# A change to a kernel

A Trainium2 kernel in raw Bass for eight cores. Each change is traced through the code before it is run; then its result is given, and at the end why.

## The inputs

The reference program's inputs, by name, type and shape, before any split over the cores:

~~~text
x: float32 [32, 128, 128]
ctx_1024: float32 [32, 120, 128]
itok_BxS2_0_2047: int32 [32, 120]
mask_SxS2_ik1: int32 [128, 120]
mask_1x1xSxS2_ik0: int32 [1, 1, 128, 120]
L0_xattn_Wq: float32 [128, 128]
L0_xattn_bq: float32 [128]
L0_xattn_Wk: float32 [128, 128]
L0_xattn_bk: float32 [128]
L0_xattn_Wv: float32 [128, 128]
L0_xattn_bv: float32 [128]
L0_xattn_Wp: float32 [128, 128]
L0_xattn_bp: float32 [128]
L0_ffn_fast_b: float32 [16, 16]
L0_ffn_w_fc: float32 [512, 128]
L0_ffn_w_proj: float32 [128, 512]
L0_ffn_u: float32 [512, 16]
L0_ffn_v: float32 [16, 128]
L0_ffn_gate: float32 []
L1_xattn_Wq: float32 [128, 128]
L1_xattn_Wk: float32 [128, 128]
L1_xattn_Wv: float32 [128, 128]
L1_ffn_Wg: float32 [128, 8]
L1_ffn_gamma: float32 [8, 128]
L1_ffn_beta: float32 [8, 128]
L1_ffn_W1: float32 [8, 128, 512]
L1_ffn_b1: float32 [8, 512]
L1_ffn_W2: float32 [8, 512, 128]
L1_ffn_b2: float32 [8, 128]
L2_xattn_Wq: float32 [8, 8]
L2_xattn_Wk: float32 [8, 8]
L2_xattn_Wv: float32 [8, 8]
L2_xattn_Wo: float32 [128, 128]
L2_xattn_bo: float32 [128]
L2_ffn_norm_g: float32 [128]
L2_ffn_norm_b: float32 [128]
L2_ffn_slot_g: float32 [128]
L2_ffn_slot_b: float32 [128]
L2_ffn_scale: float32 [1]
L2_ffn_slot_embeds: float32 [16, 64, 128]
L2_ffn_Wg: float32 [16, 128, 256]
L2_ffn_bg: float32 [16, 256]
L2_ffn_Wu: float32 [16, 128, 256]
L2_ffn_bu: float32 [16, 256]
L2_ffn_Wd: float32 [16, 256, 128]
L2_ffn_bd: float32 [16, 128]
L3_xattn_Wq: float32 [128, 128]
L3_xattn_bq: float32 [128]
L3_xattn_Wk: float32 [128, 128]
L3_xattn_bk: float32 [128]
L3_xattn_Wv: float32 [128, 128]
L3_xattn_bv: float32 [128]
L3_xattn_Wo: float32 [128, 128]
L3_xattn_bo: float32 [128]
L3_ffn_scale: float32 [128]
L3_ffn_centroids: float32 [8, 128]
L3_ffn_up_w: float32 [8, 128, 512]
L3_ffn_down_w: float32 [8, 256, 128]
~~~

## The kernel

This version passes the check below. Parts that the changes do not touch are left out, as marked.

~~~python
from contextlib import ExitStack
import numpy as np
import concourse.bass as bass
from concourse import mybir
F32 = mybir.dt.float32
BF16 = mybir.dt.bfloat16
F16 = mybir.dt.float16
I32 = mybir.dt.int32
ALU = mybir.AluOpType
ACT = mybir.ActivationFunctionType
AX = mybir.AxisListType
NCORES = 8
# ... lines 13 to 15 left out
T = NB * N
H, HD = 16, 8
E1, F1 = 8, 512
E2, SL2, F2 = 16, 64, 256
NS = E2 * SL2
E3, F3 = 8, 256
# ... lines 22 to 25 left out
BLK = 32
# ... lines 27 to 38 left out
EARLY, N_EARLY = columns(wk0=D, wv0=D, wq0=D, wp0=D, idn=128, bd=D)
KEEP, N_KEEP = columns(rank=E1, selh=H, sel=E1, v1=D, wg1=E1, gamma=E1, beta=E1, b2=E1, b1=4 * E1, norm_g=1,
                       norm_b=1, slot_g=1, slot_b=1, scale3=1, bd=E2, cent=E3, bgu=4 * E2, bq3=1, bk3=1)
MID, N_MID = columns(fc=F0, pj=F0, q1=D, k1=D, o2=D, slots=NS // 128 * D)
LATE, N_LATE = columns(q3=D, k3=D, v3=D, o3=D)
TINY, N_TINY = columns(fbt=R0, v=D, ut=F0, q8=HD, k8=HD, v8=HD, e8=D)
ROWS = ("L0_xattn_bq", "L0_xattn_bk", "L0_xattn_bv", "L0_xattn_bp", "L2_xattn_bo", "L3_xattn_bv", "L3_xattn_bo")
PER = {}
def per(stage, **counts):
    for name, n in counts.items():
        PER[f"{stage}_{name}"] = n
# ... lines 50 to 61 left out
per("m3", xx=1, xpt=3, ds_ps=1, top=7, oh_ps=1, oht=1, mk_ps=E3, xm=E3, up_ps=2 * E3,
    silu=2 * E3, sg=2 * E3, hm=2 * E3, high=2 * E3, low=2 * E3, dn_ps=2 * E3, yt=1, y_ps=1, out=1, stored=1)
RUN = dict(a2=dict(at=0), a3=dict(at=1), m1=dict(mn=0, my=0), m2=dict(mn=1), m3=dict(mn=2, my=1))
CHUNK, PIECE = 2048, 512
# ... lines 66 to 77 stand in the diff
    first = sum(n for step, n in counts.items() if step < (e, c))
    return range(min(first, PIECES), min(first + counts.get((e, c), 0), PIECES))
M3LAG = 3
# ... lines 81 to 85 left out
M3N = 11 + 4 * E3 + 2 * M3LAG + 1
def turn(stage):
    def v(name, k):
        return PER[name] * RUN.get(stage, {}).get(name[:2], 0) + k
    return v
def build(nc, t, out):
    ctx = ExitStack()
    with ctx:
# ... lines 94 to 97 left out
        sem = semaphores("", PER)
        loaded = semaphores("loaded_", ("x", "ct", "early", "rows", "c", "keep", "mid", "tiny", "mask", "late", "select",
                                        "w1", "w2", "bounce0", "bounce1"))
        made = semaphores("made_by_", PREP)
        chain = semaphores("chain_", ("vector", "pool"))
        def by(name):
            return made[next(engine for engine, names in PREP.items() if name in names)]
        def ready(name, k=1):
            engine, names = next((engine, names) for engine, names in PREP.items() if name in names)
            return made[engine], [n for n, x in enumerate(names, 1) if x == name][k - 1]
        W1 = sb("W1", [D, E1, F1])
# ... lines 109 to 116 left out
        SET = sb("SET", [D, NS])
# ... lines 118 to 122 left out
        EAR = sb("EAR", [128, N_EARLY])
# ... lines 124 to 133 left out
        def vec(name, k=0, n=1):
            at, _ = KEEP[name]
            return KEP[:, at + k:at + k + n]
# ... lines 137 to 139 left out
        IDN = early("idn")
# ... lines 141 to 147 left out
        CSQ = sb("CSQ", [D, E3])
        SGB = sb("SGB", [D, 2])
        IDB = sb("IDB", [128, 128], BF16)
        ONE = sb("ONE", [128, 128])
# ... lines 152 to 167 left out
        AQT = sb("AQT", [128, NB, D])
# ... lines 169 to 181 left out
        def aa(at, n, *shape):
            return part(AA, at, n, shape)
        QK = aa(0, 1024, 2, NB, D)
        VV = aa(1024, NB * (D + 1), NB, D + 1)
        KVM = aa(1600, NB * 144, NB, 144)
        QKM = aa(2240, 128)
        QKS = aa(2368, 128)
# ... lines 189 to 194 stand in the diff
        PTT = aa(3584, 512, NB, N)
        V1 = aa(4096, 512, NB, D)
        SQT = aa(2048, 512, NB, N)
        NM1 = aa(4608, NB)
        SM1 = aa(4616, NB)
        RM1 = aa(4624, NB)
        MH = sb("MH", [128, NB, D])
        MHT = sb("MHT", [128, NB, D])
        CWT = sb("CWT", [2 * E1, T], F16)
# ... lines 204 to 211 left out
        YT = aa(0, 512)
        ACC = ma(6656, 512, NB, N)
        SLS = ma(0, 4096).bitcast(F16).rearrange("p (e a n) -> p e a n", e=E2, a=2)
# ... lines 215 to 272 left out
        def tiny(name, rows=R0):
            at, n = TINY[name]
            return TIN[0:rows, at:at + n]
        ABS = SET[:, :].rearrange("p (a f) -> p a f", a=2)
# ... lines 277 to 289 left out
        def bank(k, lo=0, hi=512, rows=128):
            return PS[0:rows, k, lo:hi]
# ... lines 292 to 298 left out
        def _(pool):
# ... lines 300 to 311 left out
            pool.memset(VV[:, :, D:D + 1], 1.0).then_inc(by("ones"), 1)
            a1 = turn("a1")
            pool.wait_ge(*ready("ones"))
            rstd(a1, "a1", 0)
            pool.wait_ge(loaded["rows"], 16)
# ... lines 317 to 319 left out
            def split(stage, src):
                high, low = (VA[stage][:, :, :, at:at + HD].rearrange("p b h d -> p (b h) d") for at in (0, HD + 1))
                src = src.rearrange("p b (h d) -> p (b h) d", h=H)
                made = f"va{stage[1]}"
                pool.tensor_copy(high, src).then_inc(by(made), 1)
                pool.wait_ge(*ready(made, 1))
                pool.tensor_tensor(low, src, high, ALU.subtract).then_inc(by(made), 1)
            pool.wait_ge(loaded["ct"], 16)
            pool.wait_ge(*ready("k2h"))
            pool.tensor_tensor(KHL["a2"][:, 1, :], CT[:, :, :].rearrange("p b n -> p (b n)"), KHL["a2"][:, 0, :],
                               ALU.subtract).then_inc(by("k2l"), 1)
            pool.wait_ge(loaded["c"], 16)
            split("a2", C[:, :, :])
            own = [0]
            def step(ins):
# ... lines 335 to 340 stand in the diff
            step(pool.tensor_tensor(half, half, w, ALU.subtract))
            step(pool.tensor_tensor(half, half, w, ALU.add))
            pool.tensor_tensor(WPJ[:, :, :].rearrange("p c d -> p (c d)"), half, scale, ALU.mult).then_inc(by("wpj"), 1)
            rstd(a1, "a1", 1)
            pool.wait_ge(*ready("slot_mv"))
            pool.tensor_tensor(SRS, SRS, EXPO[:, :], ALU.pow).then_inc(by("slot_rs"), 1)
            pool.wait_ge(*ready("slot_rs"))
            for k in range(8):
                last = pool.tensor_scalar(SE[:, k, :], SE[:, k, :], SMV[:, k, 0:1], SRS[:, k:k + 1], ALU.subtract, ALU.mult)
            last.then_inc(by("slot_xn"), 1)
            rstd(a1, "a1", 2)
            pool.wait_ge(loaded["w1"], 16)
            pool.wait_ge(loaded["keep"], 16)
            def gain(k):
                for e in range(E1 // 2 * k, E1 // 2 * k + E1 // 2):
                    last = pool.tensor_scalar(W1G[:, e % (E1 // 2), :], W1[:, e, :], vec("gamma", e), WS, ALU.mult, ALU.mult)
                last.then_inc(by("w1g"), 1)
# ... lines 358 to 360 left out
            def attention(stage, bias):
                v = turn(stage)
# ... lines 363 to 366 left out
                for u in range(UNITS - LAST):
# ... lines 368 to 370 left out
                    pool.tensor_tensor(ETL[u % 3][0:S2], ET[u % 2][0:S2], ETH[u % 3][0:S2], ALU.subtract).then_inc(sem["at_etl"], 1)
# ... lines 372 to 380 left out
            def m2():
                v = turn("m2")
                rstd(v, "mn")
                for s in range(M2N):
# ... lines 385 to 391 left out
                    if j == 0 and 0 <= k < 8:
                        pool.wait_ge(sem["m2_high"], v("m2_high", k + 1))
                        dst = SLS[:, 2 * k:2 * k + 2, :, :]
                        pool.tensor_tensor(dst[:, :, 1, :], SLT[k % 2], dst[:, :, 0, :], ALU.subtract).then_inc(sem["m2_low"], 1)
                    e, j = divmod(s - M2E, 3)
                    n = 2 * e + j - 1
                    if j < 2 and 0 <= n < 2 * E2:
                        pool.wait_ge(sem["m2_high"], v("m2_high", 8 + n + 1))
                        dst = HTS[n // 2 % 2][:, n % 2, :, :]
                        pool.tensor_tensor(dst[:, 1, :], HT[n // 2 % 2][:, n % 2, :], dst[:, 0, :], ALU.subtract).then_inc(sem["m2_low"], 1)
            def m3():
                v = turn("m3")
                rstd(v, "mn")
                for s in range(M3N):
# ... lines 406 to 410 left out
                    if j == 0 and 0 <= n < 2 * E3:
                        pool.wait_ge(sem["m3_high"], v("m3_high", n + 1))
                        pool.tensor_tensor(HMS[n % 4][:, 1, :], HM[n % 2], HMS[n % 4][:, 0, :], ALU.subtract).then_inc(sem["m3_low"], 1)
# ... lines 414 to 419 left out
        def _(act):
            def copy(dst, src, name):
                act.activation(dst, src, ACT.Copy).then_inc(sem[name], 1)
            def wait(name, k=1):
                act.wait_ge(sem["a1_" + name], k)
            act.dma_start(CT[:, :, :], t["ct"]).then_inc(loaded["ct"], 16)
            act.wait_ge(loaded["ct"], 16)
            act.activation(KHL["a2"][:, 0, :], CT[:, :, :].rearrange("p b n -> p (b n)"), ACT.Copy).then_inc(by("k2h"), 1)
# ... lines 428 to 432 left out
            act.wait_ge(*ready("ones"))
            act.wait_ge(*ready("tiny_ps"))
            act.activation(FBV, bank(6, 0, D, R0), ACT.Copy).then_inc(by("fbv"), 1)
            act.activation(A8X, bank(6, 128, 128 + HD, HD), ACT.Copy).then_inc(by("a8x"), 1)
            act.wait_ge(loaded["mid"], 16)
            act.activation(ABS.rearrange("p a f -> p (a f)"), RAW[:, 0:2 * F0], ACT.Abs).then_inc(by("abs"), 1)
            wait("q", 3)
            act.activation(QK[:, 0, :, :], QK[:, 0, :, :], ACT.Exp).then_inc(sem["a1_exp"], 1)
            act.wait_ge(*ready("a1w_ps"))
            act.activation(A1[:, :], bank(7, 0, 128), ACT.Copy).then_inc(by("a1w"), 1)
            act.wait_ge(*ready("scales"))
            act.activation(HALF[:, 0, :], SCL[0], ACT.Copy, scale=0.5)
            act.activation(HALF[:, 1, :], SCL[1], ACT.Copy, scale=0.5).then_inc(by("half"), 1)
            wait("qt_ps")
            copy(AQT[:, :, :], bank4(2), "a1_qt")
            act.wait_ge(*ready("o2_ps"))
            act.activation(W2O[:, :], bank(6, 384, 512), ACT.Copy).then_inc(by("o2"), 1)
            wait("ot_ps")
            copy(ANT[:, :, :], bank4(2), "a1_ot")
# ... lines 452 to 457 stand in the diff
                wait("h_ps", c + 1)
                if c >= 2:
                    wait("sq", c - 1)
                act.activation(R1[:, c % 2, :], bank((1, 2, 3, 0)[c]), ACT.Relu).then_inc(sem["a1_relu"], 1)
            def keys(stage, k):
                made = f"ke{stage[1]}"
                act.wait_ge(*ready(made + "_ps", k + 1))
                act.activation(KE[stage][:, k, :], bank(KEY_BANKS[stage][k], 0, NB * S2), ACT.Copy).then_inc(by(made), 1)
            for k in range(NK):
                keys("a2", k)
            def high(k):
                act.wait_ge(*ready("beta_ps"))
                act.wait_ge(*ready("w1g", k + 1))
                act.activation(W1S[:, E1 // 2 * k:E1 // 2 * k + E1 // 2, 0:F1], W1G, ACT.Copy).then_inc(by("w1h"), 1)
# ... lines 472 to 476 left out
            act.activation(AQT[:, :, :], bank4(1), ACT.Copy, scale=float(D) ** -0.5).then_inc(sem["a1_t_sb"], 1)
# ... lines 478 to 487 left out
            for k in range(2):
                act.wait_ge(*ready("set_ps", k + 1))
                act.activation(SET[:, 512 * k:512 * k + 512], bank(5 + k), ACT.Identity, bias=SGB[:, 1:2],
                               scale=SGB[:, 0:1]).then_inc(by("set"), 1)
            def attention(stage):
# ... lines 493 to 498 left out
                act.activation(QHL[:, 0, :], bank(1), ACT.Identity, bias=0.0 if stage == "a2" else vec("bq3")).then_inc(sem["at_qh"], 1)
# ... lines 500 to 529 left out
            def m1():
                v = turn("m1")
                for s in range(M1N):
# ... lines 533 to 537 left out
                    if s >= 11:
# ... lines 539 to 550 left out
                        for p in pieces(e, c):
                            chunk = p // (CHUNK // PIECE)
                            act.wait_ge(loaded[f"bounce{chunk % 2}"], 16 * (chunk // 2 + 1))
                            src, high_half, _ = piece(p)
                            act.activation(high_half, src, ACT.Copy, scale=WS).then_inc(by("wh"), 1)
# ... lines 556 to 567 left out
            def m2():
# ... lines 569 to 571 left out
                for s in range(M2N):
                    if s == 0:
                        act.wait_ge(sem["mn_xh_ps"], v("mn_xh_ps", 1))
                        act.activation(MHT[:, :, :], bank4(0), ACT.Identity, bias=vec("norm_b"),
                                       scale=vec("norm_g")).then_inc(sem["m2_xpt"], 1)
                    e, j = divmod(s - M2E, 3)
                    n = 2 * e + j - 1
                    if j < 2 and 0 <= n < 2 * E2:
# ... lines 580 to 582 left out
                        act.activation(HTS[n // 2 % 2][:, n % 2, 0, :], HT[n // 2 % 2][:, n % 2, :], ACT.Copy).then_inc(sem["m2_high"], 1)
                    if 0 <= e < E2 and j < 2:
# ... lines 585 to 587 left out
                        act.activation(GL[e % 2][:, j, :], bank(GU[e % 2][j], 0, 256), ACT.Gelu, scale=1.0 / WS,
                                       bias=vec("bgu", 2 * e + j)).then_inc(sem["m2_gelu"], 1)
# ... lines 590 to 635 left out
            def m3():
                v = turn("m3")
                OHT = CWT.bitcast(BF16)
                for s in range(M3N):
                    if s == 4:
                        act.wait_ge(sem["mn_xh_ps"], v("mn_xh_ps", 1))
                        act.activation(MHT[:, :, :], bank4(1), ACT.Copy, scale=vec("scale3")).then_inc(sem["m3_xpt"], 1)
                        act.activation(SQT[:, :, :], bank4(1), ACT.Square, scale=vec("scale3")).then_inc(sem["m3_xpt"], 1)
                        act.activation(MHS[:, 0, :], bank(1), ACT.Copy, scale=vec("scale3")).then_inc(sem["m3_xpt"], 1)
# ... lines 645 to 656 left out
                    if j == 0 and 0 <= n < 2 * E3:
# ... lines 658 to 660 left out
                        act.activation(HMS[n % 4][:, 0, :], HM[n % 2], ACT.Copy).then_inc(sem["m3_high"], 1)
                    if s == M3N - 3:
                        act.wait_ge(sem["m3_dn_ps"], v("m3_dn_ps", 2 * E3))
                        act.activation(YT3[:, :, :], bank4(4), ACT.Copy, scale=0.5 * WS ** -2).then_inc(sem["m3_yt"], 1)
# ... lines 665 to 670 left out
        def _(dve):
            own = [0]
            def step(ins):
                own[0] += 1
                ins.then_inc(chain["vector"], 1)
                dve.wait_ge(chain["vector"], own[0])
# ... lines 677 to 695 left out
            def low(k):
                dve.wait_ge(*ready("w1h", k + 1))
                half = slice(E1 // 2 * k, E1 // 2 * k + E1 // 2)
                dve.tensor_tensor(W1S[:, half, F1:2 * F1], W1G, W1S[:, half, 0:F1], ALU.subtract).then_inc(by("w1l"), 1)
            def a1():
# ... lines 701 to 704 left out
                dve.wait_ge(loaded["x"], 16)
                stats(v, "a1", 0, x)
                norm(v, "a1", 0, x)
                dve.wait_ge(loaded["rows"], 16)
# ... lines 709 to 712 left out
                dve.tensor_tensor(kq, bank4(3, 128, S2), BC[0:S2, BK0, :].unsqueeze(1).to_broadcast([S2, NB, D]),
                                  ALU.add).then_inc(sem["a1_k"], 1)
                after("k", 1)
                step(dve.tensor_reduce(high, heads, AX.X, ALU.max))
                dve.tensor_tensor(heads, heads, high.unsqueeze(2).to_broadcast([S2, 64, HD]), ALU.subtract).then_inc(sem["a1_k"], 1)
                after("kv_ps", 2)
                dve.wait_ge(*ready("ones"))
# ... lines 720 to 724 left out
                dve.tensor_tensor(q, bank4(2), BC[:, BQ0, :].unsqueeze(1).to_broadcast([128, NB, D]), ALU.add).then_inc(sem["a1_q"], 1)
                after("q", 1)
                dve.tensor_reduce(QKM[:, 0:64], qheads, AX.X, ALU.max).then_inc(sem["a1_q"], 1)
                after("q", 2)
                dve.tensor_tensor(qheads, qheads, QKM[:, 0:64].unsqueeze(2).to_broadcast([128, 64, HD]),
                                  ALU.subtract).then_inc(sem["a1_q"], 1)
                after("kexp")
                dve.tensor_reduce(total, heads, AX.X, ALU.add).then_inc(sem["a1_kn"], 1)
                after("kn", 1)
                dve.reciprocal(inverse, total).then_inc(sem["a1_kn"], 1)
                after("exp")
                dve.tensor_reduce(QKS[:, 0:64], qheads, AX.X, ALU.add).then_inc(sem["a1_qk"], 1)
                after("kn", 2)
                dve.tensor_tensor(heads, heads, inverse.unsqueeze(2).to_broadcast([S2, 64, HD]), ALU.mult).then_inc(sem["a1_kn"], 1)
                after("qk", 1)
                dve.reciprocal(QKR[:, 0:64], QKS[:, 0:64]).then_inc(sem["a1_qk"], 1)
                after("qk", 2)
                dve.tensor_tensor(qheads, qheads, QKR[:, 0:64].unsqueeze(2).to_broadcast([128, 64, HD]),
                                  ALU.mult).then_inc(sem["a1_qk"], 1)
                dve.wait_ge(*ready("sums_ps"))
# ... lines 745 to 747 left out
                dve.wait_ge(loaded["early"], 16)
                dve.wait_ge(*ready("tiny_ps"))
# ... lines 750 to 758 left out
                dve.wait_ge(*ready("half"))
                dve.wait_ge(loaded["mid"], 16)
                w = RAW[:, 0:2 * F0].rearrange("p (a f) -> p a f", a=2)
                dve.tensor_tensor(ABS, w, HALF, ALU.is_gt)
# ... lines 763 to 770 stand in the diff
                    last = dve.reciprocal(DIN[:, 2 * h:2 * h + 2, :], ps[:, :, D:D + H])
                last.then_inc(sem["a1_o"], 1)
                after("o", 1)
# ... lines 774 to 776 left out
                        last = dve.tensor_tensor(OO[:, 2 * h + b, :].rearrange("p (h d) -> p h d", h=H),
                                                 ps[:, b, 0:D].rearrange("p (h d) -> p h d", h=H),
                                                 DIN[:, 2 * h + b, :].unsqueeze(2).to_broadcast([128, H, HD]), ALU.mult)
# ... lines 780 to 785 stand in the diff
                dve.scalar_tensor_tensor(WFC[:, :], bank(7), GATE, ABS[:, 0, :], ALU.mult, ALU.add).then_inc(by("wfc"), 1)
                dve.wait_ge(*ready("bda_ps"))
                dve.tensor_tensor(BDA[:, :], bank(4, 0, D), early("bd"), ALU.mult).then_inc(by("bda"), 1)
# ... lines 789 to 803 left out
                dve.wait_ge(loaded["keep"], 16)
                dve.wait_ge(loaded["mask"], 32)
                dve.tensor_copy(IDB[:, :], IDN)
                dve.tensor_copy(SEL[:, :], vec("sel", 0, E1)[0:2 * E1])
                dve.tensor_reduce(NEGL[:, :], IDN.rearrange("p (g a h) -> p a g h", g=4, a=2)[:, 1, :, :], AX.XY, ALU.max, negate=True)
# ... lines 809 to 813 left out
                dve.tensor_scalar(SGB[:, :], vec("slot_g", 0, 2), SCALE2, None, ALU.mult).then_inc(by("sgb"), 1)
                dve.tensor_scalar(BUS[:, :], vec("bgu", 2 * E2, 2 * E2), WS, None, ALU.mult)
                dve.tensor_scalar(CM2[:, :], vec("cent", 0, E3), -2.0, None, ALU.mult)
                dve.tensor_tensor(CSQ[:, :], vec("cent", 0, E3), vec("cent", 0, E3), ALU.mult).then_inc(by("cents"), 1)
                dve.wait_ge(*ready("k3h"))
                dve.scalar_tensor_tensor(KHL["a3"][:, 1, :], bank(7, 0, NB * S2), vec("bk3"), KHL["a3"][:, 0, :], ALU.add,
                                         ALU.subtract).then_inc(by("k3l"), 1)
# ... lines 821 to 829 left out
                dve.wait_ge(*ready("beta_ps"))
                dve.tensor_tensor(B1P[:, :], bank(6, 136, 136 + 4 * E1), vec("b1", 0, 4 * E1), ALU.add)
                dve.tensor_copy(CSB[:, :], bank(6, 168, 168 + E3)).then_inc(by("b1p"), 1)
# ... lines 833 to 848 left out
            def attention(stage, prev):
# ... lines 850 to 857 left out
                if stage == "a2":
                    dve.tensor_tensor(QHL[:, 1, :], bank(1), QHL[:, 0, :], ALU.subtract).then_inc(sem["at_ql"], 1)
                else:
                    dve.scalar_tensor_tensor(QHL[:, 1, :], bank(1), vec("bq3"), QHL[:, 0, :], ALU.add,
                                             ALU.subtract).then_inc(sem["at_ql"], 1)
# ... lines 863 to 891 left out
                for u in range(UNITS - LAST, UNITS):
                    after("exp", 2 * u + 2)
                    after("pv_ps", u - 2)
                    dve.tensor_tensor(ETL[u % 3][0:S2], ET[u % 2][0:S2], ETH[u % 3][0:S2], ALU.subtract).then_inc(sem["at_etd"], 1)
# ... lines 896 to 912 left out
            def m1():
# ... lines 914 to 920 left out
                for s in range(M1N):
# ... lines 922 to 958 left out
                    for p in pieces(*divmod(s - 11, 4)):
                        dve.wait_ge(*ready("wh", p + 1))
                        src, high_half, low_half = piece(p)
                        dve.scalar_tensor_tensor(low_half, src, WS, high_half, ALU.mult, ALU.subtract).then_inc(by("wl"), 1)
# ... lines 963 to 979 left out
            def m2():
# ... lines 981 to 986 left out
                for s in range(M2N):
# ... lines 988 to 1015 left out
                    if s == M2X + 1:
# ... lines 1017 to 1022 left out
                        dve.tensor_tensor(HLF[:, :, 1], MX4, MXH, ALU.subtract).then_inc(sem["m2_less"], 1)
# ... lines 1024 to 1037 left out
            def m3():
# ... lines 1039 to 1045 left out
                for s in range(M3N):
                    head(s, v, x, 1e-6, "at_done", 2)
                    if s == 6:
# ... lines 1049 to 1060 left out
                        dve.tensor_tensor(MHS[:, 1, :], MHT[:, :, :].rearrange("p b n -> p (b n)"), MHS[:, 0, :],
                                          ALU.subtract).then_inc(sem["m3_top"], 1)
# ... lines 1063 to 1085 left out
            attention("a2", "m1_done")
# ... lines 1087 to 1090 left out
        def _(pe):
            mm = pe.matmul
            def flip(k, src, rows=128, cols=128, n=4):
                for b in range(n):
                    last = pe.transpose(PS[0:cols, k, rows * b:rows * b + rows], src[0:rows, b, :], IDN[0:rows, 0:rows])
                return last
            def turned(k, src, name, first):
                for b in range(NB):
# ... lines 1099 to 1104 stand in the diff
            def thrice(dst, w, cols, at, src, start, stop):
                mm(dst, w[:, at:at + 128], src[:, 0, :], start=start, stop=False)
                mm(dst, w[:, at:at + 128], src[:, 1, :], start=False, stop=False)
                return mm(dst, w[:, cols + at:cols + at + 128], src[:, 0, :], start=False, stop=stop)
            def a1():
                def after(name, k=1):
# ... lines 1111 to 1127 stand in the diff
                    mm(dst, SELX[:, SEL_KL, k, :], KHL[stage][:, 1, :], start=False, stop=True).then_inc(by(f"ke{stage[1]}_ps"), 1)
                pe.wait_ge(loaded["ct"], 16)
                pe.wait_ge(loaded["early"], 16)
# ... lines 1131 to 1135 left out
                pe.wait_ge(loaded["tiny"], 16)
                e8 = tiny("e8", HD)
                mm(bank(6, 0, D, R0), tiny("fbt"), tiny("v"), start=True, stop=True)
# ... lines 1139 to 1144 stand in the diff
                inc(last, "q_ps")
                pe.wait_ge(*ready("ones"))
                pe.wait_ge(*ready("abs"))
                mm(bank(7, 0, 128), mid("q1"), mid("k1"), start=True, stop=True).then_inc(by("a1w_ps"), 1)
                mm(bank(4), ONE[:, :], ABS[:, 0, :], start=True, stop=True)
# ... lines 1150 to 1155 stand in the diff
                for h in range(2):
                    for b in range(2):
                        last = mm(bank((1, 3)[h], 256 * b, 256 * b + D + 1), QK[0:S2, 1, 2 * h + b, :],
# ... lines 1159 to 1161 left out
                pe.wait_ge(*ready("a1w"))
                pe.wait_ge(*ready("fbv"))
                mm(bank(7), FBV, tiny("ut"), start=True, stop=True).then_inc(by("low_ps"), 1)
                pe.wait_ge(*ready("a8x"))
                pe.wait_ge(*ready("half"))
                mm(bank(4, 0, D), e8, A8X.unsqueeze(1).to_broadcast([HD, H, HD]), start=True, stop=True).then_inc(by("bda_ps"), 1)
                pe.wait_ge(*ready("bdv"))
                mm(bank(6, 384, 512), BDV, mid("o2"), start=True, stop=True).then_inc(by("o2_ps"), 1)
                after("kvm")
                after("qt")
                for h in range(2):
                    for b in range(2):
# ... lines 1174 to 1187 stand in the diff
                inc(turned(0, AN, "a1_xn", NB + 1), "xn_ps")
                after("xnt", 2)
                pe.wait_ge(*ready("wfc"))
                for c in range(4):
                    inc(mm(bank((1, 2, 3, 0)[c]), WFC[:, 128 * c:128 * c + 128], ANT[:, :, :], start=True, stop=True), "h_ps")
                pe.wait_ge(loaded["select"], 16)
                pe.wait_ge(*ready("half"))
                pe.wait_ge(*ready("k2l"))
                keys("a2", 0)
                pe.wait_ge(*ready("bda"))
                keys("a2", 1)
                after("sq", 4)
                pe.wait_ge(*ready("wpj"))
                for b in range(NB):
                    for c in range(4):
# ... lines 1203 to 1212 stand in the diff
                inc(last, "v1_ps")
                after("xnt", 3)
                mm(bank(1), A1[:, :], ANT[:, :, :], start=True, stop=True).then_inc(sem["a1_t_ps"], 1)
                after("t_sb")
                for b in range(NB):
                    last = mm(bank(3, S2 * b, S2 * b + S2), AQT[:, b, :], CT[:, b, :], start=True, stop=True)
                inc(last, "s_ps")
                pe.wait_ge(*ready("k3l"))
# ... lines 1221 to 1226 stand in the diff
                inc(last, "pt_ps")
                for k, done in enumerate((1, 2)):
                    pe.wait_ge(*ready("ke3", done))
                    keys("a3", 2 + k)
                pe.wait_ge(*ready("ke3", NK))
# ... lines 1232 to 1239 left out
                pe.wait_ge(*ready("slot_xn"))
# ... lines 1241 to 1243 left out
            def attention(stage):
                v = turn(stage)
                def after(name, k=1):
                    pe.wait_ge(sem["at_" + name], v("at_" + name, k))
                if stage == "a2":
                    pe.wait_ge(*ready("masks"))
                    pe.wait_ge(*ready("consts"))
                    pe.wait_ge(*ready("ke2", NK))
                    pe.wait_ge(*ready("va2", 2))
                    pe.wait_ge(*ready("bda"))
                else:
                    pe.wait_ge(*ready("ke3", NK))
                    pe.wait_ge(*ready("va3", 2))
# ... lines 1257 to 1261 left out
                mm(bank(1), BDA[:, :] if stage == "a2" else late("q3"), ANT[:, :, :], start=True, stop=True).then_inc(sem["at_q_ps"], 1)
# ... lines 1263 to 1269 left out
                def maxima(b):
# ... lines 1271 to 1273 left out
                    pe.transpose(bank(6, 0, N), MXR.rearrange("p c h -> p (c h)"), IDN).then_inc(sem["at_mxt_ps"], 1)
                def scores(b, r):
# ... lines 1276 to 1282 left out
                    for k in range(NK):
                        for i, j in enumerate(js):
                            rows = slice(BLK * j, BLK * j + BLK)
# ... lines 1286 to 1289 left out
                def turned_scores(u):
# ... lines 1291 to 1298 left out
                    for k in range(NK):
                        for a, dst in enumerate(banks):
                            rows = slice(BLK * (2 * r + a), BLK * (2 * r + a) + BLK)
                            mm(bank(dst, N * k, N * k + N, S2), ke[rows, k, S2 * b:S2 * b + S2], QE[rows, k, N * b:N * b + N],
                               start=(stage == "a3" and k == 0), stop=False)
                def less_maxima(u):
# ... lines 1305 to 1308 left out
                    for k in range(NK):
                        for a, dst in enumerate(banks):
                            j = 2 * r + a
                            rows = slice(BLK * j, BLK * j + BLK)
                            h = NK * j + k
                            last = mm(bank(dst, N * k, N * k + N, S2), SELH[rows, h:h + 1].to_broadcast([BLK, S2]),
                                      NMX[rows, b, :], start=False, stop=(k == NK - 1))
# ... lines 1316 to 1332 left out
                warm(2, 5)
                scores(0, 1)
                warm(2, 5)
                for u in range(UNITS):
# ... lines 1337 to 1342 stand in the diff
                    if u == 0:
                        warm(4, 4)
                    if u >= 3:
# ... lines 1346 to 1349 left out
                warm(2, 6)
# ... lines 1351 to 1353 left out
                for b in range(NB):
                    last = mm(bank(1, 128 * b, 128 * b + 128), ANT[:, b, :], W2O[:, :] if stage == "a2" else late("o3"),
                              start=True, stop=True)
                last.then_inc(sem["at_proj_ps"], 1)
            def m1():
# ... lines 1359 to 1361 left out
                for s in range(M1N):
                    if s == 5:
                        pe.wait_ge(loaded["w2"], 16)
# ... lines 1365 to 1367 left out
                        pe.wait_ge(*ready("w1l", 1))
                        pe.wait_ge(*ready("b1p", 1))
# ... lines 1370 to 1376 stand in the diff
                        after("xht", 2)
                        for b in range(NB):
                            last = mm(bank(2, E1 * b, E1 * b + E1), ANT[:, b, :], WGT, start=True, stop=True)
                        last.then_inc(sem["m1_sc_ps"], 1)
                    if s >= 11:
                        e, c = divmod(s - 11, 4)
                        if e < E1:
# ... lines 1384 to 1389 left out
                            flat = MHT[:, :, :].rearrange("p b n -> p (b n)").bitcast(F16)
# ... lines 1391 to 1415 left out
            def m2():
# ... lines 1417 to 1419 left out
                for s in range(M2N):
                    if s == 0:
                        warm(5, 14)
                        turned(0, MH, "mn_xh", v("mn_xh", 1)).then_inc(sem["mn_xh_ps"], 1)
                        pe.wait_ge(*ready("set", 2))
# ... lines 1425 to 1503 left out
            def m3():
# ... lines 1505 to 1508 left out
                def mask(e):
                    mm(bank(e % 2), IDB[0:E3, e:e + 1].to_broadcast([E3, 128]), OHT[0:E3, :], start=True,
                       stop=True).then_inc(sem["m3_mk_ps"], 1)
                for s in range(M3N):
                    if s == 5:
                        pe.wait_ge(*ready("cents", 1))
                    if s == 3:
                        warm(5, 14)
                        turned(1, MH, "mn_xh", v("mn_xh", 1)).then_inc(sem["mn_xh_ps"], 1)
                    if s == 5:
                        after("xpt", 2)
                        for b in range(NB):
                            dst = bank(2, E3 * b, E3 * b + E3)
                            mm(dst, MHT[:, b, :], CM2[:, :], start=True, stop=False)
# ... lines 1523 to 1528 stand in the diff
                        last.then_inc(sem["m3_oh_ps"], 1)
                    if s == 9:
                        after("oht")
# ... lines 1532 to 1537 stand in the diff
                    e, j = divmod(s - 11, 4)
                    if 0 <= e < E3 and j % 2 == 0:
                        c = j // 2
# ... lines 1541 to 1550 left out
                        if c == 0 and e + 2 < E3:
# ... lines 1552 to 1554 left out
                    if j == 0 and 0 <= n < 2 * E3:
                        after("low", n + 1)
                        thrice(bank(4), WBS[:, n // 2, :], F3, 128 * (n % 2), HMS[n % 4], n == 0,
                               n == 2 * E3 - 1).then_inc(sem["m3_dn_ps"], 1)
# ... lines 1559 to 1565 left out
        def _(sp):
            def load(name, dst):
                sp.dma_start(dst, t[name]).then_inc(loaded[name], 16)
# ... lines 1569 to 1577 left out
            sp.dma_start(MKI[:, 0, :], t["mask1"]).then_inc(loaded["mask"], 16)
            sp.dma_start(MKI[:, 1, :], t["mask2"]).then_inc(loaded["mask"], 16)
# ... lines 1580 to 1582 left out
            for i in range(SPLIT // CHUNK):
                if i >= 2:
                    sp.wait_ge(*ready("wl", CHUNK // PIECE * (i - 1)))
                sp.dma_start(BOUNCE[i % 2], t["split"][:, CHUNK * i:CHUNK * i + CHUNK]).then_inc(loaded[f"bounce{i % 2}"], 16)
# ... lines 1587 to 1589 left out
def kernel(**inputs):
# ... lines 1591 to 1610 left out
    every = dict(
        early=pack(EARLY, 128, wk0=g["L0_xattn_Wk"].T, wv0=g["L0_xattn_Wv"].T, wq0=g["L0_xattn_Wq"].T, wp0=g["L0_xattn_Wp"].T,
                   idn=eye, bd=(head[:, None] == head[None, :]).astype(np.float32)),
        keep=pack(KEEP, 128, rank=np.tile(np.arange(E1, 0, -1, dtype=np.float32), (128, 1)),
                  selh=np.tile(eye[0:H, 0:H], (2, 1)),
                  sel=np.tile(eye[0:E1, 0:E1], (2, 1)), v1=g["L1_xattn_Wv"].T, wg1=g["L1_ffn_Wg"], gamma=g["L1_ffn_gamma"].T,
                  beta=g["L1_ffn_beta"].T, b2=g["L1_ffn_b2"].T, b1=cols(g["L1_ffn_b1"]), norm_g=cols(g["L2_ffn_norm_g"]),
# ... lines 1618 to 1627 left out
        rows=np.concatenate([g[name].reshape(-1) for name in ROWS] + [g["L0_ffn_gate"].reshape(1), g["L2_ffn_scale"].reshape(1)])[None],
        select=np.stack([select(0, 1), select(2), select(0, 2), select(1)], axis=1),
        mask1=g["mask_SxS2_ik1"], mask2=g["mask_1x1xSxS2_ik0"].reshape(N, S2),
        w1=g["L1_ffn_W1"].transpose(1, 0, 2), w2=g["L1_ffn_W2"].reshape(E1, F1 // 128, 128, D).transpose(2, 0, 1, 3),
# ... lines 1632 to 1650 left out
~~~

## The check

Each version is built for the chip and then run in the instruction-level simulator with its race detector on. The run must end, and the outputs must be finite and agree with the reference within bounds. A version can fail by a data race, a semaphore race, a deadlock, NaN or inf, wrong values, a read of memory that it has not written, or a refusal by the build. The simulator fills memory that was never written with NaN and refuses most reads of bytes that still belong to an earlier tile.

## Change 1, to the kernel above

~~~diff
--- before.py
+++ after.py
@@ -66,12 +66,12 @@
 SPLIT = 3 * E2 * F2 + 2 * E3 * F3 + E3 * F3
 PIECES = SPLIT // PIECE
 PREP = dict(
-    pool=("ones", "k2l", "va2", "va2", "wpj", "slot_rs", "slot_xn", "w1g", "va3", "va3", "w1g"),
-    scalar=("k2h", "fbv", "a8x", "abs", "a1w", "half", "o2", "k3h", "ke2", "ke2", "ke2", "ke2", "w1h", "ke3", "ke3", "ke3", "ke3", "set", "set",
+    pool=("ones", "k2l", "va2", "va2", "betas", "wpj", "slot_rs", "slot_xn", "w1g", "va3", "va3", "w1g"),
+    scalar=("k2h", "fbv", "a8x", "abs", "a1w", "half", "o2", "k3h", "betar", "ke2", "ke2", "ke2", "ke2", "w1h", "ke3", "ke3", "ke3", "ke3", "set", "set",
             "w1h") + ("wh",) * PIECES,
     vector=("scales", "bdv", "compared", "wfc", "bda", "slot_stats", "slot_aggr", "slot_mv", "consts", "masks", "sgb", "cents",
             "k3l", "b1p", "w1l", "v3", "w1l") + ("wl",) * PIECES,
-    tensor=("tiny_ps", "a1w_ps", "sums_ps", "low_ps", "bda_ps", "o2_ps", "k3_ps", "ke2_ps", "ke2_ps", "beta_ps", "ke2_ps", "ke2_ps",
+    tensor=("tiny_ps", "a1w_ps", "sums_ps", "low_ps", "bda_ps", "o2_ps", "betar_ps", "k3_ps", "ke2_ps", "ke2_ps", "beta_ps", "ke2_ps", "ke2_ps",
             "ke3_ps", "ke3_ps", "ke3_ps", "ke3_ps", "v3_ps", "set_ps", "set_ps"))
 def pieces(e, c):
     counts = {(i, j): 2 if j == 2 else 1 for i in range(1, E1 + 1) for j in range(4) if (i, j) > (1, 0)}
@@ -189,6 +189,7 @@
         QKR = aa(2496, 128)
         OO = aa(2624, 512, NB, D)
         DIN = aa(3136, NB * H, NB, H)
+        BETAS = aa(2240, 256, 2, 128)
         R1 = aa(0, 1024, 2, T)
         R2 = aa(1024, 2048, 4, T)
         SS = aa(3072, NB * S2, NB, S2)
@@ -335,6 +336,13 @@
                 own[0] += 1
                 ins.then_inc(chain["pool"], 1)
                 pool.wait_ge(chain["pool"], own[0])
+            pool.wait_ge(loaded["keep"], 16)
+            pool.wait_ge(sem["a1_kn"], 2)
+            pool.wait_ge(sem["a1_qk"], 2)
+            step(pool.memset(BETAS, 0.0))
+            for r in range(2):
+                last = pool.tensor_copy(BETAS[:, r, :].rearrange("p (g c) -> p g c", g=4)[:, :, r], vec("beta", 4 * r, 4))
+            last.then_inc(by("betas"), 1)
             w, half, scale = mid("pj"), HALF[:, 1, :], SCL[1]
             pool.wait_ge(*ready("compared"))
             step(pool.tensor_tensor(half, ABS[:, 1, :], half, ALU.subtract))
@@ -452,6 +460,8 @@
             act.wait_ge(loaded["keep"], 16)
             act.wait_ge(*ready("k3_ps"))
             act.activation(KHL["a3"][:, 0, :], bank(7, 0, NB * S2), ACT.Identity, bias=vec("bk3")).then_inc(by("k3h"), 1)
+            act.wait_ge(*ready("betar_ps"))
+            act.activation(AQT[:, :, :].rearrange("p b n -> p (b n)"), bank(5), ACT.Copy).then_inc(by("betar"), 1)
             wait("xn_ps", 2)
             copy(ANT[:, :, :], bank4(0), "a1_xnt")
             for c in range(4):
@@ -763,8 +773,6 @@
                 dve.scalar_tensor_tensor(HALF, w, -1.0, HALF, ALU.mult, ALU.is_gt).then_inc(by("compared"), 1)
                 dve.wait_ge(*ready("compared"))
                 w, half = RAW[:, 0:F0], HALF[:, 0, :]
-                step(dve.tensor_tensor(ABS[:, 0, :], ABS[:, 0, :], half, ALU.subtract))
-                step(dve.tensor_tensor(ABS[:, 0, :], ABS[:, 0, :], w, ALU.subtract))
                 for h in range(2):
                     after("num_ps", h + 1)
                     ps = bank((0, 1)[h]).rearrange("p (b n) -> p b n", b=2)
@@ -780,6 +788,8 @@
                 last.then_inc(sem["a1_o"], 1)
                 after("o", 2)
                 dve.tensor_tensor(OO[:, :, :], OO[:, :, :], QK[:, 0, :, :], ALU.add).then_inc(sem["a1_o"], 1)
+                step(dve.tensor_tensor(ABS[:, 0, :], ABS[:, 0, :], half, ALU.subtract))
+                step(dve.tensor_tensor(ABS[:, 0, :], ABS[:, 0, :], w, ALU.subtract))
                 step(dve.tensor_tensor(ABS[:, 0, :], ABS[:, 0, :], w, ALU.add))
                 step(dve.tensor_tensor(ABS[:, 0, :], ABS[:, 0, :], SCL[0], ALU.mult))
                 dve.wait_ge(*ready("low_ps"))
@@ -1099,6 +1109,10 @@
                     pe.wait_ge(sem[name], first + b)
                     last = pe.transpose(bank(k, 128 * b, 128 * b + 128), src[:, b, :], IDN)
                 return last
+            def warm_up(k, n):
+                table = EAR[:, 0:512].bitcast(BF16).rearrange("p (n a) -> p a n", a=2)[:, 1, :]
+                for _ in range(n):
+                    mm(bank(k), table[:, 0:128], table, start=True, stop=True)
             def warm(k, n):
                 for _ in range(n):
                     mm(bank(k), SELX[:, SEL_QH, 0, :], SELX[:, SEL_QH, :, :], start=True, stop=True)
@@ -1111,17 +1125,18 @@
                     pe.wait_ge(sem["a1_" + name], k)
                 def inc(ins, name):
                     ins.then_inc(sem["a1_" + name], 1)
-                def beta(experts):
-                    pe.wait_ge(loaded["keep"], 16)
-                    pe.wait_ge(loaded["w1"], 16)
-                    pe.wait_ge(*ready("o2"))
-                    for e in experts:
-                        for c in range(4):
-                            last = mm(bank(6, 136 + 4 * e + c, 137 + 4 * e + c), W1[:, e, 128 * c:128 * c + 128], vec("beta", e),
-                                      start=True, stop=True)
-                    if experts[-1] == E1 - 1:
-                        pe.wait_ge(*ready("cents"))
-                        mm(bank(6, 168, 168 + E3), ONE[:, :], CSQ[:, :], start=True, stop=True).then_inc(by("beta_ps"), 1)
+                def beta_rows(r):
+                    for g in range(4):
+                        last = mm(bank(5)[BLK * g:BLK * g + BLK, :], BETAS[:, r, BLK * g:BLK * g + BLK], W1[:, 4 * r + g, :],
+                                  start=(r == 0), stop=(r == 1))
+                    return last
+                def beta_columns():
+                    rows = IDN.rearrange("p (g r) -> p r g", g=4)[:, 0:2, :]
+                    b1 = bank(6, 136, 136 + 4 * E1).rearrange("p (r g c) -> p r g c", r=2, g=4)
+                    for c in range(4):
+                        mm(b1[:, :, :, c], AQT[:, c, :], rows, start=True, stop=True)
+                    pe.wait_ge(*ready("cents"))
+                    mm(bank(6, 168, 168 + E3), ONE[:, :], CSQ[:, :], start=True, stop=True).then_inc(by("beta_ps"), 1)
                 def keys(stage, k):
                     dst = bank(KEY_BANKS[stage][k], 0, NB * S2)
                     mm(dst, SELX[:, SEL_KH, k, :], KHL[stage][:, 0, :], start=True, stop=False)
@@ -1139,6 +1154,7 @@
                 mm(bank(6, 128, 128 + HD, HD), tiny("q8", HD), tiny("k8", HD), start=True, stop=True)
                 mm(bank(6, 256, 384), e8, tiny("v8", HD).unsqueeze(1).to_broadcast([HD, H, HD]), start=True,
                    stop=True).then_inc(by("tiny_ps"), 1)
+                warm_up(2, 5)
                 after("xnt", 1)
                 for b in range(NB):
                     last = mm(bank(2, 128 * b, 128 * b + 128), ANT[:, b, :], early("wq0"), start=True, stop=True)
@@ -1150,6 +1166,7 @@
                 for c in range(4):
                     last = mm(bank(5, 0, D), ONE[:, :], ABS[:, 1, D * c:D * c + D], start=(c == 0), stop=(c == 3))
                 last.then_inc(by("sums_ps"), 1)
+                warm_up(1, 6)
                 after("kn", 3)
                 after("vv")
                 after("qk", 3)
@@ -1174,14 +1191,16 @@
                         last = mm(bank((0, 1)[h], 256 * b, 256 * b + D + H), AQT[:, 2 * h + b, :], KVM[:, 2 * h + b, :],
                                   start=True, stop=True)
                     inc(last, "num_ps")
-                beta(range(2))
+                pe.wait_ge(*ready("betas"))
+                pe.wait_ge(loaded["w1"], 16)
+                beta_rows(0)
                 after("o", 3)
                 inc(flip(2, OO), "ot_ps")
                 after("ot")
                 for b in range(NB):
                     last = mm(bank(3, 128 * b, 128 * b + 128), ANT[:, b, :], early("wp0"), start=True, stop=True)
                 inc(last, "proj_ps")
-                beta(range(2, 4))
+                beta_rows(1).then_inc(by("betar_ps"), 1)
                 pe.wait_ge(loaded["late"], 16)
                 pe.wait_ge(*ready("wfc"))
                 mm(bank(7, 0, NB * S2), late("k3"), CT[:, :, :], start=True, stop=True).then_inc(by("k3_ps"), 1)
@@ -1203,10 +1222,13 @@
                         last = mm(bank(1, 128 * b, 128 * b + 128), R2[:, c, 128 * b:128 * b + 128], WPJ[:, c, :],
                                   start=(c == 0), stop=(c == 3))
                 inc(last, "dn_ps")
-                beta(range(4, E1))
+                pe.wait_ge(*ready("o2"))
+                pe.wait_ge(*ready("betar"))
+                beta_columns()
                 for k in (2, 3):
                     pe.wait_ge(*ready("ke2", k - 1))
                     keys("a2", k)
+                warm_up(0, 5)
                 inc(turned(0, AN, "a1_xn", 2 * NB + 1), "xn_ps")
                 for b in range(NB):
                     last = mm(bank(2, 128 * b, 128 * b + 128, S2), CT[:, b, :], vec("v1", 0, D), start=True, stop=True)
@@ -1221,6 +1243,7 @@
                 for k, done in enumerate((3, 4)):
                     pe.wait_ge(*ready("ke2", done))
                     keys("a3", k)
+                warm_up(0, 5)
                 after("p")
                 for b in range(NB):
                     last = pe.transpose(bank(0, 128 * b, 128 * b + 128, S2), SS[:, b, :], IDN)
@@ -1337,6 +1360,8 @@
                     b, r = divmod(u, 2)
                     if b + 1 < NB:
                         scores(b + 1, r)
+                    if stage == "a2" and u in (2, 3):
+                        warm(7, u)
                     turned_scores(u)
                     if r == 0:
                         maxima(b)
@@ -1370,7 +1395,10 @@
                     if s == 11 + 4 * E1 // 2:
                         pe.wait_ge(*ready("w1l", 2))
                     if s == 3:
+                        pe.wait_ge(*ready("set", 2))
+                        warm(5, 6)
                         turned(1, MH, "mn_xh", v("mn_xh", 1)).then_inc(sem["mn_xh_ps"], 1)
+                        warm(5, 4)
                     if s == 11 + 1:
                         turned(0, AN, "my_xn", v("my_xn", 1)).then_inc(sem["m1_xn_ps"], 1)
                     if s == 11 + 3:
@@ -1523,6 +1551,7 @@
                             last = mm(dst, SQT[:, b, :], ONE[:, 0:E3], start=False, stop=True)
                         last.then_inc(sem["m3_ds_ps"], 1)
                     if s == 7:
+                        warm(6, 6)
                         after("top", 6)
                         for b in range(NB):
                             last = pe.transpose(bank(3, 128 * b, 128 * b + 128, E3), SMALL[:, 3, b, :], IDN)
@@ -1532,6 +1561,7 @@
                     if s == 10:
                         for e in range(2):
                             mask(e)
+                        warm(6, 5)
                     if s == M3N - 2:
                         after("yt")
                         flip(5, YT3).then_inc(sem["m3_y_ps"], 1)
~~~

### Trace

1. Hunks in order.
 - PREP: `betas` (pool), `betar` (scalar), `betar_ps` (tensor).
 - `BETAS = aa(2240, 256, 2, 128)`, over QKM and QKS.
 - Pool: three waits, a memset and two copies into BETAS.
 - Scalar: bank 5 to AQT, `betar`.
 - Vector: two ABS[:,0,:] steps moved later.
 - PE: `warm_up`; `beta` replaced by `beta_rows` (bank 5) and `beta_columns` (bank 6).
 - Warm matmuls: banks 2, 1, 0, 0 in a1, bank 7 in a2, bank 5 in m1, bank 6 in m3.

2. Do the PREP counts match issue order?
 - Pool: ones 1, k2l 2, va2 3 and 4, betas 5, wpj 6. The code runs `split("a2")`, then BETAS, then WPJ.
 - Scalar: o2 7, k3h 8, betar 9, ke2 10. The code has k3h, betar, then the relus and `keys`.
 - Tensor: tiny 1, a1w 2, sums 3, low 4, bda 5, o2 6, betar_ps 7, k3 8, ke2 9 and 10, beta_ps 11, ke2 12 and 13. The PE code issues in that order. The counts agree.

3. BETAS covers columns 2240 to 2495: QKM (2240..2367) and QKS (2368..2495). KVM ends at 2176, QKR starts at 2496 and OO at 2624. Can the Pool memset overtake a reader of QKM or QKS?
 - `pool.wait_ge(sem["a1_qk"], 2)` follows the reciprocal of QKS[:,0:64].
 - QKM[:,0:64] is read by the q subtraction (q=3). ACT waits `wait("q", 3)`, and its exp gates qk=1.
 - The k side's `high` is read before k=2, which the k exponential needs; `total` is read by the reciprocal giving kn=2. Where those names lie is left out, but both waits cover them.

4. Later overlay: R2 is 1024..3071 and covers BETAS. Its writer follows the relus, which wait on `h_ps`. Those matmuls are issued after both `beta_rows`, and the Trainium skill's TensorE page says matmuls complete in program order. R2 cannot come early.

5. BETAS contents: `step(pool.memset(BETAS, 0.0))` waits before the copies. For r=0, columns 0, 32, 64, 96 take beta of experts 0..3; for r=1, columns 1, 33, 65, 97 take experts 4..7. Shapes are [128,4] on both sides, in SBUF, legal for Pool. `keep` is waited on.

6. `beta_rows`: lhsT [128,32], rhs W1[:,4r+g,:] [128,512], output partitions 32g..32g+31 of bank 5, one full bank.
 - Start at r=0 and stop at r=1, with four distinct quadrants, so no start clears another group. Between them PE writes banks 2 and 3 only.
 - Row 32g+r holds expert 4r+g; the other rows are finite zeros.
 - Bank 5's earlier reader, of the sums, precedes `scales`; ACT's `half` waits on that, and PE waited on `half` before bda_ps.

7. Does anything overwrite bank 5 before ACT copies it? KEY_BANKS is left out. `keys("a2", 0)`, which might use bank 5, comes after `after("xnt", 2)`. ACT makes that copy after betar on a strict FIFO queue, so its increment follows betar.
 - AQT's old reader is num_ps, earlier in PE order than betar_ps. Its next writer is the `t_sb` activation of bank(1), whose input PE issues after `beta_columns`.

8. `beta_columns`: IDN as "p r g", first two r, selects columns 32g+r, so out[d,r,g] = AQT[32g+r, 128c+d]. The destination column is 136 + 16r + 4g + c = 136 + 4e + c for e = 4r+g, the old layout. Each start=True clears bits only; nothing there accumulates across calls. `cents` is still waited on and beta_ps still follows.

9. Removed `beta` waits: keep, w1, o2. w1 is still waited on before `beta_rows(0)`, and keep comes through betas. Was o2 shielding anything in between? ACT does o2 before the ot copy, and PE waits `after("ot")`; only banks 5 and 2 are written before that. `beta_columns` waits on o2 itself.

10. Moved Vector steps: w and half are bound before the loops and no printed line rebinds them. The subtract, subtract, add, multiply order is kept with `step` waits, and `half` is still only read. Pool's HALF[:,1,:] is separate. Values are unchanged.

11. Can the new waits form a cycle? Pool waits on qk=2, which needs ACT's exp and DVE's reduce. The Pool work they need in printed lines (ones, first rstd) comes earlier. PE waits on betas; ACT waits on betar_ps, issued before k3_ps, which it waits on anyway. No cycle appears.

12. `warm_up` reads the high bf16 halves of EAR[:,0:512], all loaded under `early`, finite; 128 weight columns, 512 moving columns. `warm_up(2,5)` precedes q in bank 2, and no earlier printed reader of bank 2 exists.

13. `warm_up(1, 6)` stands before `after("vv")`. Could bank 1 still hold V for DVE's VV add?
 - The lines placing V (1131 to 1135) and reading it (720 to 724) are left out. K is in bank 3, q in bank 2; banks 4, 5, 6 and 7 are written before `vv` in the old code too, which leaves 0 or 1 for V.
 - The first transpose's bank is also unprinted. If V is in bank 1, this is a PSUM race, since `abs` does not order PE behind vv. The printed lines do not settle it.

14. First `warm_up(0,5)`: bank 0's last readers are relu 4 and DVE's sq 4, both covered by `after("sq", 4)`, and before them DVE reads before o=3. The transpose after it waits on no ke2 read, so it already needs bank 0 free of those. Second: bank 0 was read for xnt 3, which PE waited on. Both are ordered.

15. `warm(7, u)` at u=2, 3 in a2: the k3 readers of bank 7 are covered by `k3l`. The guarded work at `u >= 3` comes later in the iteration; its bank is left out. m1's bank 5 warms follow `ready("set", 2)`, made by ACT at top level. m3's bank 6 warms come before s=11, and the masks use banks 0 and 1.

16. No fault is established. The new data path is ordered and its layout reproduces the old columns. The riskiest proven access, BETAS over QKM and QKS, is closed by `pool.wait_ge(sem["a1_qk"], 2)` with the kn wait. The residual risk is a bank conflict at `warm_up(1, 6)`, ahead of the warm in bank 7. A pass is expected, with a data race as the alternative.

Verdict before the run: it passes the check (chance of passing: 66 in 100).

### Result

The version passed the check. It also gave the right result on a Trainium2 chip.

## Why change 1 passed

A near version produced NaN or inf:

~~~text
NonfiniteError: EAR has 272 nan elements, 1.66015625%
~~~

From that version to this one (the hunks that bear on the fault; 9 others are left out):

~~~diff
--- before.py
+++ after.py
@@ -1110,5 +1111,5 @@
                 return last
             def warm_up(k, n):
-                table = EAR[:, 0:256].bitcast(F16)
+                table = EAR[:, 0:512].bitcast(BF16).rearrange("p (n a) -> p a n", a=2)[:, 1, :]
                 for _ in range(n):
                     mm(bank(k), table[:, 0:128], table, start=True, stop=True)
~~~

The easiest break is `warm_up`, whose matmuls reread the fp32 weights in EAR under a 16-bit dtype. The line that keeps it right is `table = EAR[:, 0:512].bitcast(BF16).rearrange("p (n a) -> p a n", a=2)[:, 1, :]`. Element 1 of each pair is the high half of an fp32: its sign, its 8 exponent bits and 7 mantissa bits. That is a bf16, finite when the weight is finite.

The near version had `table = EAR[:, 0:256].bitcast(F16)`, which takes both halves. A low half is mantissa bits; read as fp16, its 5 exponent bits are all ones in about 1 case in 32, which is a NaN or, rarely, inf. A high half does so only at fp32 exponents of 248 and up.

The message reports 272 NaNs at 1.66015625%, so 16384 elements were checked: 128 by 128, the shape of `table[:, 0:128]`. The message names only EAR; the stationary operand is likely. Its 8192 low halves would give about 256. No printed line reads the warm-up product, yet the check refuses NaN on the way. The rule comes from the number formats in the code and from that check. `pe.wait_ge(loaded["early"], 16)` makes the bytes loaded.

The trace in hindsight. The forecast was right. Step 12 decided it: "reads the high bf16 halves of EAR[:,0:512], all loaded under `early`, finite". It did not say why the high half matters, and step 16 named the BETAS overlay as the riskiest access instead.

The BETAS range 2240 to 2495, the column 136 + 16r + 4g + c and the PREP positions recount correctly.

Step 13 rested on left-out lines for V's bank; the run reported no race at `warm_up(1, 6)`, and the chip result was right. Steps 3, 7 and 15 also leaned on unprinted lines (the k exponential, KEY_BANKS, the guarded bank). No second fault was named.

To carry over. When dummy matmuls reread fp32 data through a 16-bit bitcast, check which half each element takes and under which format: the high half as bf16 stays finite for finite weights, while the low half as fp16 can be NaN.
